# Two SAGE convolutions and a batch-normalised edge-message layer on five hand-synchronised engine programs

A Trainium2 kernel in raw Bass, reviewed for correctness before it was run.

## The reference

~~~python
import numpy as np
import jax
import jax.numpy as jnp
def _softmax(x, axis=-1):
    return jax.nn.softmax(x, axis=axis)
def _gelu(x):
    return jax.nn.gelu(x, approximate=True)
def _silu(x):
    return jax.nn.silu(x)
def _sigmoid(x):
    return jax.nn.sigmoid(x)
def _layernorm(x, axis=-1, eps=1e-05):
    m = jnp.mean(x, axis=axis, keepdims=True)
    v = jnp.var(x, axis=axis, keepdims=True)
    return (x - m) / jnp.sqrt(v + eps)
def _scatter_add(tgt, idx, src, axis=0):
    return tgt.at[idx].add(src)
def _segment_sum(src, seg, n):
    return jax.ops.segment_sum(src, seg, n)
kernel_name = 'mk_gnn_preln_d2_gnn_r8_7b52c6'
def setup_inputs(seed: int=0):
    np.random.seed(seed)
    _w = jnp.asarray
    def _rec_inputs():
        import jax
        import jax.numpy as jnp
        _gk = jax.random.key(seed)
        x = -0.000202 + 1 * jax.random.normal(jax.random.fold_in(_gk, 1), (6250, 128), jnp.float32)
        src = jax.random.randint(jax.random.fold_in(_gk, 2), (100000,), 0, 6250, jnp.int32)
        dst = jnp.minimum((6250 * jax.random.uniform(jax.random.fold_in(_gk, 3), (100000,)) ** 2.0).astype(jnp.int32), 49999)
        _o = jnp.argsort(dst, stable=True)
        src = src[_o]
        dst = dst[_o]
        edge_attr_128 = -4.21973e-05 + 0.999841 * jax.random.normal(jax.random.fold_in(_gk, 11), (100000, 128), jnp.float32)
        return (x, src, dst, edge_attr_128)
    x, src, dst, edge_attr_128 = _rec_inputs()
    def _L0_gnn_setup():
        import jax, jax.numpy as jnp
        import numpy as np
        N = 6250
        E = 100000
        F_IN = 128
        H = 128
        def _sage_conv(x, src, dst, W_nbr, W_root, b):
            msgs = x[src]
            summed = jax.ops.segment_sum(msgs, dst, num_segments=N)
            deg = jax.ops.segment_sum(jnp.ones((src.shape[0], 1), x.dtype), dst, num_segments=N)
            agg = summed / jnp.maximum(deg, 1.0)
            return agg @ W_nbr + x @ W_root + b
        key = jax.random.key(seed)
        ks = jax.random.split(key, 8)
        s = 1.0 / np.sqrt(F_IN)
        sh = 1.0 / np.sqrt(H)
        return {'x': jax.random.normal(ks[0], (N, F_IN), dtype=jnp.float32), 'edge_index': jax.random.randint(ks[1], (2, E), 0, N, dtype=jnp.int64), 'W1_nbr': jax.random.normal(ks[2], (F_IN, H), dtype=jnp.float32) * s, 'W1_root': jax.random.normal(ks[3], (F_IN, H), dtype=jnp.float32) * s, 'b1': jnp.zeros((H,), dtype=jnp.float32), 'W2_nbr': jax.random.normal(ks[4], (H, H), dtype=jnp.float32) * sh, 'W2_root': jax.random.normal(ks[5], (H, H), dtype=jnp.float32) * sh, 'b2': jnp.zeros((H,), dtype=jnp.float32)}
    _L0_gnn_all = _L0_gnn_setup()
    _L0_gnn_in = {k: v for k, v in _L0_gnn_all.items() if k in ('W1_nbr', 'W1_root', 'b1', 'W2_nbr', 'W2_root', 'b2')}
    del _L0_gnn_all
    def _L1_gnn_setup():
        import jax, jax.numpy as jnp
        import numpy as np
        BN_EPS = 1e-05
        key = jax.random.key(seed)
        k1, k2, k3, k4 = jax.random.split(key, 4)
        N, E, H, ED = (12500, 75000, 128, 128)
        node_feats = jax.random.normal(k1, (N, H), dtype=jnp.float32)
        edge_feats = jax.random.normal(k2, (E, ED), dtype=jnp.float32)
        W = jax.random.normal(k3, (2 * H, 2 * H + ED), dtype=jnp.float32) * 0.05
        b = jnp.zeros((2 * H,), dtype=jnp.float32)
        gamma = jnp.ones((2 * H,), dtype=jnp.float32)
        beta = jnp.zeros((2 * H,), dtype=jnp.float32)
        edge_index = jax.random.randint(k4, (2, E), 0, N, dtype=jnp.int64)
        return {'node_feats': node_feats, 'edge_feats': edge_feats, 'W': W, 'b': b, 'gamma': gamma, 'beta': beta, 'edge_index': edge_index}
    _L1_gnn_all = _L1_gnn_setup()
    _L1_gnn_in = {k: v for k, v in _L1_gnn_all.items() if k in ('W', 'b', 'gamma', 'beta')}
    del _L1_gnn_all
    return {'x': x, 'src': src, 'dst': dst, 'edge_attr_128': edge_attr_128, 'L0_gnn_W1_nbr': _L0_gnn_in['W1_nbr'], 'L0_gnn_W1_root': _L0_gnn_in['W1_root'], 'L0_gnn_b1': _L0_gnn_in['b1'], 'L0_gnn_W2_nbr': _L0_gnn_in['W2_nbr'], 'L0_gnn_W2_root': _L0_gnn_in['W2_root'], 'L0_gnn_b2': _L0_gnn_in['b2'], 'L1_gnn_W': _L1_gnn_in['W'], 'L1_gnn_b': _L1_gnn_in['b'], 'L1_gnn_gamma': _L1_gnn_in['gamma'], 'L1_gnn_beta': _L1_gnn_in['beta']}
def reference(x, src, dst, edge_attr_128, L0_gnn_W1_nbr, L0_gnn_W1_root, L0_gnn_b1, L0_gnn_W2_nbr, L0_gnn_W2_root, L0_gnn_b2, L1_gnn_W, L1_gnn_b, L1_gnn_gamma, L1_gnn_beta):
    import jax
    import jax.numpy as jnp
    def _L0_gnn_ref(x, edge_index, W1_nbr, W1_root, b1, W2_nbr, W2_root, b2):
        import jax, jax.numpy as jnp
        import numpy as np
        N = 6250
        E = 100000
        F_IN = 128
        H = 128
        def _sage_conv(x, src, dst, W_nbr, W_root, b):
            msgs = x[src]
            summed = jax.ops.segment_sum(msgs, dst, num_segments=N)
            deg = jax.ops.segment_sum(jnp.ones((src.shape[0], 1), x.dtype), dst, num_segments=N)
            agg = summed / jnp.maximum(deg, 1.0)
            return agg @ W_nbr + x @ W_root + b
        src, dst = (edge_index[0], edge_index[1])
        h = jax.nn.relu(_sage_conv(x, src, dst, W1_nbr, W1_root, b1))
        out = _sage_conv(h, src, dst, W2_nbr, W2_root, b2)
        return out
    def _L1_gnn_ref(node_feats, edge_feats, W, b, gamma, beta, edge_index):
        import jax, jax.numpy as jnp
        import numpy as np
        BN_EPS = 1e-05
        H = node_feats.shape[1]
        src = edge_index[0]
        dst = edge_index[1]
        z = jnp.concatenate([node_feats[src], node_feats[dst], edge_feats], axis=1)
        z = z @ W.T + b
        mean = jnp.mean(z, axis=0)
        var = jnp.mean(jnp.square(z - mean), axis=0)
        z = (z - mean) * jax.lax.rsqrt(var + BN_EPS) * gamma + beta
        msg = jax.nn.sigmoid(z[:, :H]) * jax.nn.softplus(z[:, H:])
        agg = jnp.zeros_like(node_feats).at[src].add(msg)
        return node_feats + agg
    edge_index = jnp.stack([src, dst])
    h = jnp.maximum(_layernorm(x, axis=-1), 0.0)
    x = x + _L0_gnn_ref(h, edge_index, L0_gnn_W1_nbr, L0_gnn_W1_root, L0_gnn_b1, L0_gnn_W2_nbr, L0_gnn_W2_root, L0_gnn_b2)
    h = jnp.maximum(_layernorm(x, axis=-1), 0.0)
    x = x + _L1_gnn_ref(h, edge_attr_128, L1_gnn_W, L1_gnn_b, L1_gnn_gamma, L1_gnn_beta, edge_index)
    return x
_drawn_inputs = setup_inputs
def setup_inputs(seed=0):
    import zlib
    import numpy as np
    out = dict(_drawn_inputs(seed))
    spreads = {'L0_gnn_b1': (0.0, 0.316),
     'L0_gnn_b2': (0.0, 0.305),
     'L1_gnn_b': (0.0, 0.8),
     'L1_gnn_gamma': (1.0, 0.2),
     'L1_gnn_beta': (0.0, 0.1)}
    factors = {}
    for name, (base, spread) in spreads.items():
        noise = np.random.default_rng([zlib.crc32(name.encode()), seed]).standard_normal(out[name].shape)
        drawn = base * np.exp(spread * noise) if base else spread * noise
        out[name] = jnp.asarray(drawn.astype(out[name].dtype))
    for name, factor in factors.items():
        out[name] = (out[name] * factor).astype(out[name].dtype)
    return out
~~~

## The kernel

A first version; none has passed the check yet.

The kernel runs the whole two-layer graph network in one launch with explicit semaphores. Edges are sorted by destination, so each group of 512 is aggregated by one-hot matmuls over the few 128-node windows it touches, with an extra column counting degrees. The edge layer projects nodes once, keeps the destination half in SBUF as three bf16 parts, gathers the source half, and gathers batch statistics in a first pass. A second pass forms the messages, merges repeated sources inside each 128-edge tile, and scatters them into four DRAM accumulators that are summed at the end.

~~~python
import concourse.bass as bass
from concourse import mybir
from contextlib import ExitStack
from types import SimpleNamespace
def build_gnn(nc, x, src_cols, dst_cols, src_rows, dst_rows, edge_t, w1n, w1r, w2n, w2r, b1, b2,
              wab, wc, lb, gamma_beta, out, edges):
    F32, BF16, I32, I16 = mybir.dt.float32, mybir.dt.bfloat16, mybir.dt.int32, mybir.dt.int16
    ALU = mybir.AluOpType
    ACT = mybir.ActivationFunctionType
    AX = mybir.AxisListType
    ds = bass.ds
    P = 128
    NP, F = x.shape
    NT = NP // P
    NB = 7
    NI = NT // NB
    GT = 4
    GE = GT * P
    NG = edge_t.shape[0]
    TILES = NG * GT
    E = edges
    SL = 4
    ITER = NG // SL
    H2 = 2 * F
    EPS = 1e-5
    assert NI * NB == NT and ITER * SL == NG and NG % 4 == 0
    HALF = NG // 2
    ctx = ExitStack()
    with ctx:
        def sb(name, shape, dt=F32):
            return ctx.enter_context(nc.sbuf_tensor(name, shape, dt))
        def dram(name, shape, dt=F32):
            return nc.dram_tensor(name, shape, dt).ap()
        def sem(name):
            return ctx.enter_context(nc.semaphore(name))
        h_tab = [dram("h0_tab", (NP, F)), dram("h1_tab", (NP, F))]
        p_tab = dram("p_tab", (NP, H2))
        z_tab = dram("z_tab", (NG, P, 2 * GE))
        acc_tab = [dram(f"acc{k}_tab", (NP + P, F)) for k in range(GT)]
        win_tab = dram("win_tab", (NG,), I32)
        src16_tab = dram("src16_tab", (NG, GE), I16)
        dst16_tab = dram("dst16_tab", (NG, GE), I16)
        X = sb("X", [P, NT, F])
        H = sb("H", [P, NT, F])
        Q = sb("Q", [P, 3, NT, H2], BF16)
        stats = sb("stats", [P, 2, NG, 6])
        src_i = sb("src_i", [P, TILES], I32)
        src_f = sb("src_f", [P, TILES])
        dst_f = sb("dst_f", [P, TILES])
        scat_i = sb("scat_i", [P, TILES], I32)
        W1N, W1R, W2N, W2R = (sb(n, [P, F]) for n in ("W1N", "W1R", "W2N", "W2R"))
        WAB = sb("WAB", [P, 2 * H2])
        WC = sb("WC", [P, H2])
        B1, B2 = sb("B1", [P, F]), sb("B2", [P, F])
        LB = sb("LB", [P, H2])
        GB = sb("GB", [P, 4])
        iota_i = sb("iota_i", [P, F], I32)
        iota = sb("iota", [P, F])
        lower = sb("lower", [P, F])
        ident = sb("ident", [P, F])
        win_i = sb("win_i", [P, 2, NT], I32)
        wneg = sb("wneg", [P, NT])
        wpos = sb("wpos", [P, NT])
        words = sb("words", [1, NG], I32)
        idx_slot = sb("idx_slot", [P, SL * GT], I32)
        small = sb("small", [P, 8, NB])
        bn = sb("bn", [P, 24])
        ARENA = 13000
        arena = sb("arena", [P, ARENA])
        def carve(at, *shape, dt=F32):
            n = 1
            for d in shape:
                n *= d
            w = n if dt in (F32, I32) else n // 2
            assert at + w <= ARENA, (at, w)
            v = arena[:, at:at + w]
            if dt != F32:
                v = v.bitcast(dt)
            if len(shape) == 2:
                v = v.rearrange("p (a b) -> p a b", a=shape[0])
            elif len(shape) == 3:
                v = v.rearrange("p (a b c) -> p a b c", a=shape[0], b=shape[1])
            return v, at + w
        AGG, a_agg = carve(0, NT, F + 1)
        rows, a = carve(a_agg, SL * GT, F + 1)
        onehot, a = carve(a, GT, P)
        s16, a = carve(a, 2, GE, dt=I16)
        junk, a = carve(a, P)
        cnt, a = carve(a, TILES)
        dr_i, b = carve(0, 2, GE, dt=I32)
        sr_i, b = carve(b, 2, GE, dt=I32)
        dr16, b = carve(b, 2, GE, dt=I16)
        sr16, b = carve(b, 2, GE, dt=I16)
        dst_i, b = carve(b, TILES, dt=I32)
        gmin, b = carve(b, 2)
        gmax, b = carve(b, 2)
        gmn_i, b = carve(b, 2, dt=I32)
        gmx_i, b = carve(b, 2, dt=I32)
        gw_i, b = carve(b, 2, dt=I32)
        assert b <= a_agg
        zero, _ = carve(a_agg, 10 * F)
        mean_s, a = carve(a_agg, NB, F)
        h_s, a = carve(a, NB, F)
        mean_t, a = carve(a, NB, F)
        h_t, a = carve(a, NB, F)
        o_s, a = carve(a, NB, F)
        xc, a = carve(a, NB, F)
        hq_s, a = carve(0, NB, F)
        hq_t, a = carve(a, NB, F)
        p_s, a = carve(a, NB, H2)
        q_s, a = carve(a, NB, H2)
        prow, a = carve(0, SL * GT, H2)
        ebuf, a = carve(a, 2, GE)
        d16, a = carve(a, 2, GE, dt=I16)
        oht, a = carve(a, GE, dt=BF16)
        zt, a = carve(a, 2, 2 * GE)
        zb, a = carve(a, 2, 2 * GE)
        zin, a = carve(0, 2, 2 * GE)
        s16b, a = carve(a, 2, GE, dt=I16)
        U, a = carve(a, 2, GE)
        R, a = carve(a, 2, GE)
        L, a = carve(a, 2, GE)
        msg_t, a = carve(a, 2, GE)
        msg, a = carve(a, 2, GE)
        same, a = carve(a, 2, GE)
        drow, a = carve(a, SL, GE)
        fin, a = carve(0, 2, GT, NB * F)
        PS = ctx.enter_context(nc.psum_tensor("PS", [P, 8, 512], F32))
        ps_agg = PS[:, 0, 0:F + 1]
        def banks(n):
            return PS[:, n:n + 2, :].rearrange("p a b -> p (a b)")[:, 0:NB * F]
        def bc(ap, n):
            return ap.unsqueeze(2).to_broadcast([ap.shape[0], ap.shape[1], n])
        def rep(ap, n):
            return ap.unsqueeze(1).to_broadcast([ap.shape[0], n, ap.shape[1]])
        def sems(stem, *names):
            return SimpleNamespace(**{n: sem(f"{stem}_{n}") for n in names})
        def ring(name, n):
            return [sem(f"{name}{k}") for k in range(n)]
        in_idx, in_x, in_w = sem("in_idx"), sem("in_x"), sem("in_w")
        iota_done, consts = sem("iota_done"), sem("consts")
        natural_ready = sem("natural_ready")
        natural_stored, words_in = sem("natural_stored"), sem("words_in")
        zero_ready, acc_zeroed = sem("zero_ready"), sem("acc_zeroed")
        chain = sem("dve_chain")
        ln = sems("ln", "step", "var", "root", "ready", "stored")
        conv = [sems(f"conv{c}", "onehot_ready", "sum_ready", "sum_added", "group_done", "finished")
                for c in range(2)]
        for c in range(2):
            conv[c].idx_ready = ring(f"conv{c}_idx_ready", SL)
            conv[c].rows_landed = ring(f"conv{c}_rows_landed", SL)
        s16_landed, counted = ring("s16_landed", 2), sem("counted")
        node = [sems(f"node{c}", "step", "mean_ready", "h_staged", "turned", "mean_t_ready", "h_t_ready",
                     "product", "var", "root", "ready", "stored") for c in range(2)]
        pq = sems("pq", "staged", "turned", "evicted", "product", "rest", "part", "p_ready", "p_stored")
        p1 = sems("pass1", "oht_ready", "oht_used", "evicted", "done", "z_ready", "z_free", "stats_done")
        p1.idx_ready, p1.rows_landed = ring("pass1_idx_ready", SL), ring("pass1_rows_landed", SL)
        p1.edges_landed, p1.z_stored = ring("pass1_edges_landed", 2), ring("pass1_z_stored", 2)
        norm = sems("norm", "step", "var", "root", "ready")
        p2 = sems("pass2", "act_step", "dve_step", "funcs_done", "same_ready", "msg_t_ready", "turned",
                  "msg_ready", "merged", "drow_ready")
        p2.z_in, p2.scattered = ring("pass2_z_in", 2), ring("pass2_scattered", GT)
        fin_in, fin_out, fin_step = ring("fin_in", 2), ring("fin_out", 2), sem("fin_step")
        def stepper(eng, s, base=0):
            n = [0]
            def step(ins):
                n[0] += 1
                ins.then_inc(s, 1)
                eng.wait_ge(s, base + n[0])
            step.n = n
            return step
        def windows(eng, g):
            word = nc.values_load(words[0:1, ds(g, 1)], engines=(eng.engine,), min_val=0,
                                  max_val=64 * (NT - 1) + NT - 1,
                                  skip_runtime_bounds_check_because="dst lies in the padded nodes")
            return eng.snap(word // 64), eng.snap(word % 64 + 1)
        def window(w):
            return nc.s_assert_within(w, 0, NT - 1,
                                      skip_runtime_bounds_check_because="dst lies in the padded nodes")
        def tick(eng, reg):
            eng.reg_add(reg, reg, 1)
            return eng.snap(reg, min_val=1, max_val=NG * NT)
        def rows_of(tab, i):
            return tab[ds(i * (NB * P), NB * P), :].rearrange("(j p) f -> p j f", p=P)
        def row16(tab, g):
            return tab[ds(g, 1), :].to_broadcast([P, GE])
        def square(tab, g):
            return tab[ds(g, 1)].rearrange("a p e -> (a p) e")
        block = ctx.enter_context(nc.Block())
        @block.sync
        def _(sp):
            sp.dma_start(dr_i[0:HALF], dst_rows.rearrange("(p c) e -> p c e", c=2)).then_inc(in_idx, 16)
            sp.dma_start(sr_i[0:HALF], src_rows.rearrange("(p c) e -> p c e", c=2)).then_inc(in_idx, 16)
            sp.dma_start(dst_i, dst_cols).then_inc(in_idx, 16)
            sp.dma_start(src_i[:], src_cols).then_inc(in_idx, 16)
            sp.dma_start(X[:], x.rearrange("(j p) f -> p j f", p=P)).then_inc(in_x, 16)
            for t, d in ((W1N, w1n), (W1R, w1r), (W2N, w2n), (W2R, w2r), (WC, wc), (WAB, wab),
                         (B1, b1.to_broadcast([P, F])), (B2, b2.to_broadcast([P, F])),
                         (LB, lb.to_broadcast([P, H2])), (GB, gamma_beta)):
                sp.dma_start(t[:], d).then_inc(in_w, 16)
            sp.wait_ge(natural_ready, 3)
            sp.dma_start(dst16_tab.rearrange("(p c) e -> p c e", c=2), dr16[0:HALF]).then_inc(natural_stored, 16)
            sp.dma_start(src16_tab.rearrange("(p c) e -> p c e", c=2), sr16[0:HALF]).then_inc(natural_stored, 16)
            sp.dma_start(win_tab.rearrange("(p c) -> p c", c=2), gw_i[0:HALF]).then_inc(natural_stored, 16)
            sp.wait_ge(natural_stored, 48)
            sp.dma_start(words[:], win_tab.rearrange("(a g) -> a g", a=1)).then_inc(words_in, 16)
            sp.wait_ge(zero_ready, 1)
            for k in range(1, GT):
                sp.dma_start(acc_tab[k].rearrange("(p r c) f -> p r (c f)", p=P, c=10),
                             rep(zero, 5)).then_inc(acc_zeroed, 16)
            sp.dma_start(acc_tab[0][NP:NP + P, :], zero[:, 0:F]).then_inc(acc_zeroed, 16)
            with sp.Fori(0, NI) as i:
                sp.wait_ge(ln.ready, i + 1)
                sp.dma_start(rows_of(h_tab[0], i), H[:, ds(i * NB, NB), :]).then_inc(ln.stored, 16)
            with sp.Fori(0, NG // 2) as i:
                for q in range(2):
                    sp.wait_ge(counted, i * (2 * GT) + (q + 1) * GT)
                    sp.dma_start(s16[:, q, :], row16(src16_tab, i * 2 + q)).then_inc(s16_landed[q], 16)
            for c, tab, src in ((0, h_tab[1], H), (1, acc_tab[0], X)):
                with sp.Fori(0, NI) as i:
                    sp.wait_ge(node[c].ready, i + 1)
                    sp.dma_start(rows_of(tab, i), src[:, ds(i * NB, NB), :]).then_inc(node[c].stored, 16)
            with sp.Fori(0, NI) as i:
                sp.wait_ge(pq.p_ready, i + 1)
                sp.dma_start(rows_of(p_tab, i), p_s).then_inc(pq.p_stored, 16)
            def load_edges(g, q):
                sp.dma_start(ebuf[:, q, :], square(edge_t, g)).then_inc(p1.edges_landed[q], 16)
                sp.dma_start(d16[:, q, :], row16(dst16_tab, g)).then_inc(p1.edges_landed[q], 16)
            def store_z(g, q):
                sp.wait_ge(p1.z_ready, g + 3)
                sp.dma_start(square(z_tab, g), zb[:, q, :]).then_inc(p1.z_stored[q], 16)
            sp.wait_ge(pq.p_stored, 16 * NI)
            sp.wait_ge(pq.part, 3 * NI)
            sp.sem_inc(p1.z_free, 2)
            load_edges(0, 0)
            load_edges(1, 1)
            for g in range(2):
                store_z(g, g)
                sp.wait_ge(p1.done, g + SL + 1)
                load_edges(g + 2, g)
            with sp.Fori(1, NG // 2 - 1) as i:
                for q in range(2):
                    g = i * 2 + q
                    sp.wait_ge(p1.z_stored[q], i * 16)
                    sp.sem_inc(p1.z_free, 1)
                    store_z(g, q)
                    sp.wait_ge(p1.done, g + SL + 1)
                    load_edges(g + 2, q)
            for q in range(2):
                sp.wait_ge(p1.z_stored[q], 16 * (NG // 2 - 1))
                sp.sem_inc(p1.z_free, 1)
                store_z(NG - 2 + q, q)
            for q in range(2):
                sp.wait_ge(p1.z_stored[q], 16 * (NG // 2))
            sp.wait_ge(norm.ready, 1)
            with sp.Fori(0, NG // 2) as i:
                for q in range(2):
                    g = i * 2 + q
                    sp.wait_ge(p2.funcs_done, g + 1)
                    sp.wait_ge(p2.same_ready, g + 1)
                    sp.dma_start(zin[:, q, :], square(z_tab, g)).then_inc(p2.z_in[q], 16)
                    sp.dma_start(s16b[:, q, :], row16(src16_tab, g)).then_inc(p2.z_in[q], 16)
            def store_out(i):
                q = i % 2
                sp.wait_ge(fin_step, 3 * (i + 1))
                sp.dma_start(rows_of(out, i), fin[:, q, 0, :].rearrange("p (j f) -> p j f", f=F)
                             ).then_inc(fin_out[q], 16)
            for k in range(GT):
                sp.wait_ge(p2.scattered[k], 16 * NG)
            for i in range(NI):
                q = i % 2
                if i >= 2:
                    sp.wait_ge(fin_out[q], 16 * (i // 2))
                for k in range(GT):
                    sp.dma_start(fin[:, q, k, :].rearrange("p (j f) -> p j f", f=F),
                                 rows_of(acc_tab[k], i)).then_inc(fin_in[q], 16)
                if i >= 1:
                    store_out(i - 1)
            store_out(NI - 1)
            sp.wait_ge(fin_out[0], 16 * ((NI + 1) // 2))
            sp.wait_ge(fin_out[1], 16 * (NI // 2))
        @block.gpsimd
        def _(pool):
            nc.gpsimd.iota(iota_i[:], pattern=[[1, F]], base=0, channel_multiplier=0).then_inc(iota_done, 1)
            nc.gpsimd.iota(win_i[:, 0, :], pattern=[[-P, NT]], base=0, channel_multiplier=0).then_inc(iota_done, 1)
            nc.gpsimd.iota(win_i[:, 1, :], pattern=[[P, NT]], base=0, channel_multiplier=1).then_inc(iota_done, 1)
            def gather_all(k, table, buf, width):
                with pool.Fori(0, ITER) as i:
                    for s in range(SL):
                        pool.wait_ge(k.idx_ready[s], i + 1)
                        for t in range(s * GT, s * GT + GT):
                            nc.gpsimd.indirect_dma_start(buf[:, t, 0:width], None, table,
                                                         bass.IndirectOffsetOnAxis(idx_slot[:, t:t + 1], 0)
                                                         ).then_inc(k.rows_landed[s], 16)
            pool.wait_ge(ln.stored, 16 * NI)
            gather_all(conv[0], h_tab[0], rows, F)
            pool.wait_ge(node[0].stored, 16 * NI)
            gather_all(conv[1], h_tab[1], rows, F)
            pool.wait_ge(pq.p_stored, 16 * NI)
            gather_all(p1, p_tab, prow, H2)
            def scatter(g, s, first=False):
                pool.wait_ge(p2.drow_ready, g + 3)
                for k in range(GT):
                    if not first:
                        pool.wait_ge(p2.scattered[k], g * 16)
                    t = s * GT + k
                    nc.gpsimd.indirect_dma_start(acc_tab[k], bass.IndirectOffsetOnAxis(idx_slot[:, t:t + 1], 0),
                                                 drow[:, s, k * F:(k + 1) * F], None,
                                                 compute_op=ALU.add).then_inc(p2.scattered[k], 16)
            pool.wait_ge(acc_zeroed, 16 * GT)
            pool.wait_ge(node[1].stored, 16 * NI)
            for s in range(SL):
                scatter(s, s, first=s == 0)
            with pool.Fori(1, ITER) as i:
                for s in range(SL):
                    scatter(i * SL + s, s)
        @block.scalar
        def _(act):
            act.wait_ge(in_idx, 64)
            def put_idx(table, g, s, signal):
                return nc.scalar.copy(idx_slot[:, s * GT:(s + 1) * GT], table[:, ds(g * GT, GT)]).then_inc(signal, 1)
            with act.Fori(0, NI) as i:
                act.wait_ge(ln.var, i + 1)
                nc.scalar.activation(small[:, 3, :], small[:, 2, :], ACT.Sqrt).then_inc(ln.root, 1)
            for c in range(2):
                k, n = conv[c], node[c]
                for s in range(SL):
                    put_idx(src_i, s, s, k.idx_ready[s])
                with act.Fori(0, ITER - 1) as i:
                    for s in range(SL):
                        g = i * SL + s
                        act.wait_ge(k.group_done, g + 1)
                        put_idx(src_i, g + SL, s, k.idx_ready[s])
                act.wait_ge(k.group_done, NG)
                act.wait_ge(k.finished, 1)
                with act.Fori(0, NI) as i:
                    nc.scalar.copy(h_s, H[:, ds(i * NB, NB), :]).then_inc(n.h_staged, 1)
                    act.wait_ge(n.turned, i + 1)
                    nc.scalar.copy(h_t.rearrange("p a b -> p (a b)"), banks(2)).then_inc(n.h_t_ready, 1)
                    if c == 1:
                        act.wait_ge(n.var, i + 1)
                        nc.scalar.activation(small[:, 3, :], small[:, 2, :], ACT.Sqrt).then_inc(n.root, 1)
            act.wait_ge(node[1].ready, NI)
            def pq_group(i, first=False):
                nc.scalar.copy(hq_s, H[:, ds(i * NB, NB), :]).then_inc(pq.staged, 1)
                act.wait_ge(pq.product, i + 1)
                if not first:
                    act.wait_ge(pq.p_stored, i * 16)
                nc.scalar.copy(p_s, PS[:, 0:NB, 0:H2]).then_inc(pq.p_ready, 1)
                for j in range(3):
                    act.wait_ge(pq.rest, i * 3 + j + 1)
                    nc.scalar.copy(Q[:, j, ds(i * NB, NB), :], q_s).then_inc(pq.part, 1)
            pq_group(0, first=True)
            with act.Fori(1, NI) as i:
                pq_group(i)
            def evict(g, q):
                act.wait_ge(p1.done, g + SL + 1)
                act.wait_ge(p1.z_ready, g + 1)
                nc.scalar.copy(zt[:, q, :], PS[:, 2 * q:2 * q + 2, :].rearrange("p a b -> p (a b)")
                               ).then_inc(p1.evicted, 1)
            act.wait_ge(pq.p_stored, 16 * NI)
            act.sem_inc(p1.evicted, 2)
            for s in range(SL):
                put_idx(src_i, s, s, p1.idx_ready[s])
            with act.Fori(0, ITER - 1) as i:
                for s in range(SL):
                    g = i * SL + s
                    evict(g, s % 2)
                    put_idx(src_i, g + SL, s, p1.idx_ready[s])
            for s in range(SL):
                evict(NG - SL + s, s % 2)
            act.wait_ge(norm.var, 1)
            nc.scalar.activation(bn[:, 6:8], bn[:, 4:6], ACT.Sqrt).then_inc(norm.root, 1)
            def funcs(g, q, n):
                act.wait_ge(p2.z_in[q], n * 32 + 32)
                act.wait_ge(p2.msg_t_ready, g + 1)
                za, zc = zin[:, q, 0:GE], zin[:, q, GE:2 * GE]
                nc.scalar.activation(U[:, q, :], za, ACT.Exp, scale=bn[:, 12:13], bias=bn[:, 13:14]
                                     ).then_inc(p2.act_step, 1)
                nc.scalar.activation(L[:, q, :], zc, ACT.Abs, scale=bn[:, 9:10], bias=bn[:, 11:12]
                                     ).then_inc(p2.act_step, 1)
                nc.scalar.activation(R[:, q, :], zc, ACT.Relu, scale=bn[:, 9:10], bias=bn[:, 11:12]
                                     ).then_inc(p2.act_step, 1)
                act.wait_ge(p2.act_step, g * 4 + 2)
                nc.scalar.activation(L[:, q, :], L[:, q, :], ACT.Exp, scale=-1.0).then_inc(p2.act_step, 1)
                act.wait_ge(p2.act_step, g * 4 + 4)
                nc.scalar.activation(L[:, q, :], L[:, q, :], ACT.Ln, bias=1.0).then_inc(p2.funcs_done, 1)
            def drain_rows(g, s, first=False):
                act.wait_ge(p2.merged, g + 3)
                if not first:
                    for k in range(GT):
                        act.wait_ge(p2.scattered[k], g * 16 - 16 * (SL - 1))
                nc.scalar.copy(drow[:, s, :], PS[:, 4 + s % 2, :])
                put_idx(scat_i, g, s, p2.drow_ready)
            act.wait_ge(norm.ready, 1)
            act.sem_inc(p2.funcs_done, 2)
            act.sem_inc(p2.drow_ready, 2)
            for g in range(SL):
                funcs(g, g % 2, g // 2)
                if g >= 2:
                    drain_rows(g - 2, g - 2, first=True)
            for g in range(SL, 2 * SL):
                funcs(g, g % 2, g // 2)
                drain_rows(g - 2, (g - 2) % SL, first=g - 2 < SL)
            with act.Fori(2, ITER) as i:
                for s in range(SL):
                    g = i * SL + s
                    funcs(g, s % 2, i * 2 + s // 2)
                    drain_rows(g - 2, (s - 2) % SL)
            for g in (NG - 2, NG - 1):
                drain_rows(g, g % SL)
        @block.vector
        def _(dve):
            v = nc.vector
            step = stepper(dve, chain)
            dve.wait_ge(iota_done, 3)
            step(v.tensor_copy(iota[:], iota_i[:]))
            step(v.tensor_copy(wneg[:], win_i[:, 0, :]))
            step(v.tensor_copy(wpos[:], win_i[:, 1, :]))
            step(v.tensor_scalar(ident[:], iota[:], wpos[:, 0:1], None, ALU.is_equal))
            v.tensor_scalar(lower[:], iota[:], wpos[:, 0:1], None, ALU.is_lt).then_inc(consts, 1)
            v.memset(zero, 0.0).then_inc(zero_ready, 1)
            dve.wait_ge(in_idx, 64)
            d, s_ = dr_i[0:HALF], sr_i[0:HALF]
            v.tensor_copy(dr16[0:HALF], d).then_inc(natural_ready, 1)
            v.tensor_copy(sr16[0:HALF], s_).then_inc(natural_ready, 1)
            step(v.tensor_reduce(gmn_i[0:HALF], d, AX.X, ALU.min))
            step(v.tensor_reduce(gmx_i[0:HALF], d, AX.X, ALU.max))
            step(v.tensor_scalar(gmn_i[0:HALF], gmn_i[0:HALF], 7, None, ALU.logical_shift_right))
            step(v.tensor_scalar(gmx_i[0:HALF], gmx_i[0:HALF], 7, None, ALU.logical_shift_right))
            v.scalar_tensor_tensor(gw_i[0:HALF], gmn_i[0:HALF], 64.0, gmx_i[0:HALF], ALU.mult, ALU.add
                                   ).then_inc(natural_ready, 1)
            step(v.tensor_copy(src_f[:], src_i[:]))
            step(v.tensor_copy(dst_f[:], dst_i))
            def inverse_root(step, var, root, inv, tmp):
                step(v.reciprocal(inv, root))
                step(v.tensor_tensor(tmp, inv, inv, ALU.mult))
                step(v.tensor_tensor(tmp, tmp, var, ALU.mult))
                step(v.tensor_scalar(tmp, tmp, -0.5, 1.5, ALU.mult, ALU.add))
                step(v.tensor_tensor(inv, inv, tmp, ALU.mult))
            def layer_norm(i, step, var_ready, root, out_h):
                xs = X[:, ds(i * NB, NB), :]
                step(v.tensor_reduce(small[:, 0, :], xs, AX.X, ALU.add))
                step(v.tensor_scalar(small[:, 1, :], small[:, 0, :], -1.0 / F, None, ALU.mult))
                step(v.tensor_tensor(xc, xs, bc(small[:, 1, :], F), ALU.add))
                step(v.tensor_tensor(o_s, xc, xc, ALU.mult))
                step(v.tensor_reduce(small[:, 0, :], o_s, AX.X, ALU.add))
                v.tensor_scalar(small[:, 2, :], small[:, 0, :], 1.0 / F, EPS, ALU.mult, ALU.add
                                ).then_inc(var_ready, 1)
                dve.wait_ge(root, i + 1)
                inverse_root(step, small[:, 2, :], small[:, 3, :], small[:, 4, :], small[:, 5, :])
                return v.scalar_tensor_tensor(out_h, xc, 0.0, bc(small[:, 4, :], F), ALU.max, ALU.mult)
            dve.wait_ge(in_x, 16)
            dve.wait_ge(acc_zeroed, 16 * GT)
            LN_STEPS = 10
            with dve.Fori(0, NI) as i:
                st = stepper(dve, ln.step, i * LN_STEPS)
                layer_norm(i, st, ln.var, ln.root, H[:, ds(i * NB, NB), :]).then_inc(ln.ready, 1)
                dve.wait_ge(ln.ready, i + 1)
                assert st.n[0] == LN_STEPS
            def sum_by_window(k, g, pair):
                lo, hi = windows(dve, g)
                with dve.Fori(lo, hi) as w:
                    n, w = tick(dve, pair), window(w)
                    v.scalar_tensor_tensor(onehot, bc(dst_f[:, ds(g * GT, GT)], P), wneg[:, ds(w, 1)],
                                           rep(iota[:], GT), ALU.add, ALU.is_equal).then_inc(k.onehot_ready, 1)
                    dve.wait_ge(k.sum_ready, n)
                    dve.wait_ge(k.sum_added, n)
                    a = AGG[:, ds(w, 1), :].rearrange("p a b -> p (a b)")
                    v.tensor_tensor(a, a, ps_agg, ALU.add).then_inc(k.sum_added, 1)
            def count_repeats(g, q, n):
                dve.wait_ge(s16_landed[q], n * 16 + 16)
                for k in range(GT):
                    dve.wait_ge(counted, g * GT + 2 * GT + k)
                    v.scalar_tensor_tensor(junk, s16[:, q, k * P:(k + 1) * P], src_f[:, ds(g * GT + k, 1)],
                                           lower[:], ALU.is_equal, ALU.mult,
                                           accum_out=cnt[:, ds(g * GT + k, 1)]).then_inc(counted, 1)
            dve.wait_ge(natural_stored, 48)
            dve.wait_ge(words_in, 16)
            NODE_STEPS = [3, 15]
            for c in range(2):
                k, n = conv[c], node[c]
                v.memset(AGG, 0.0).then_inc(k.sum_added, 1)
                step(v.memset(rows[:, :, F:F + 1], 1.0))
                pair = dve.alloc_register(f"dve_pair{c}")
                dve.reg_mov(pair, 0)
                if c == 0:
                    dve.sem_inc(counted, 2 * GT)
                with dve.Fori(0, NG // 2) as i:
                    for q in range(2):
                        sum_by_window(k, i * 2 + q, pair)
                        if c == 0:
                            count_repeats(i * 2 + q, q, i)
                dve.wait_ge(k.group_done, NG)
                dve.wait_ge(k.sum_added, tick(dve, pair))
                if c == 0:
                    dve.wait_ge(counted, (NG + 2) * GT)
                    big, _ = carve(a_agg, TILES)
                    step(v.tensor_scalar(bn[:, 0:1], wpos[:, 0:1], float(NP), None, ALU.add))
                    step(v.tensor_scalar(big, src_f[:], -1.0, bn[:, 0:1], ALU.mult, ALU.add))
                    step(v.tensor_scalar(cnt, cnt, 0.0, None, ALU.is_gt))
                    step(v.tensor_tensor(big, big, cnt, ALU.mult))
                    step(v.tensor_tensor(scat_i[:], big, src_f[:], ALU.add))
                dve.sem_inc(k.finished, 1)
                with dve.Fori(0, NI) as i:
                    st = stepper(dve, n.step, i * NODE_STEPS[c])
                    deg = AGG[:, ds(i * NB, NB), F:F + 1].rearrange("p a b -> p (a b)")
                    st(v.tensor_scalar(small[:, 6, :], deg, 1.0, None, ALU.max))
                    st(v.reciprocal(small[:, 7, :], small[:, 6, :]))
                    v.tensor_tensor(mean_s, AGG[:, ds(i * NB, NB), 0:F], bc(small[:, 7, :], F), ALU.mult
                                    ).then_inc(n.mean_ready, 1)
                    dve.wait_ge(n.turned, i + 1)
                    v.tensor_copy(mean_t.rearrange("p a b -> p (a b)"), banks(0)).then_inc(n.mean_t_ready, 1)
                    dve.wait_ge(n.product, i + 1)
                    hs, xs = H[:, ds(i * NB, NB), :], X[:, ds(i * NB, NB), :]
                    product = banks(4).rearrange("p (a b) -> p a b", b=F)
                    st(v.tensor_tensor(o_s, product, rep((B1 if c == 0 else B2)[:], NB), ALU.add))
                    if c == 0:
                        v.tensor_scalar(hs, o_s, 0.0, None, ALU.max).then_inc(n.ready, 1)
                    else:
                        st(v.tensor_tensor(xs, xs, o_s, ALU.add))
                        st(layer_norm(i, st, n.var, n.root, hs))
                        v.tensor_tensor(xs, xs, hs, ALU.add).then_inc(n.ready, 1)
                    dve.wait_ge(n.ready, i + 1)
                    assert st.n[0] == NODE_STEPS[c], st.n
            with dve.Fori(0, NI) as i:
                dve.wait_ge(pq.turned, i + 1)
                v.tensor_copy(hq_t.rearrange("p a b -> p (a b)"), banks(0)).then_inc(pq.evicted, 1)
                dve.wait_ge(pq.product, i + 1)
                v.tensor_tensor(q_s, PS[:, 0:NB, H2:2 * H2], rep(LB[:], NB), ALU.add).then_inc(pq.rest, 1)
                for j in range(2):
                    dve.wait_ge(pq.part, i * 3 + j + 1)
                    v.tensor_tensor(q_s, q_s, Q[:, j, ds(i * NB, NB), :], ALU.subtract).then_inc(pq.rest, 1)
                dve.wait_ge(pq.part, i * 3 + 3)
            def onehot_by_window(g, q, n, pair):
                lo, hi = windows(dve, g)
                dve.wait_ge(p1.edges_landed[q], n * 32 + 32)
                with dve.Fori(lo, hi) as w:
                    m, w = tick(dve, pair), window(w)
                    dve.wait_ge(p1.oht_used, m)
                    v.tensor_scalar(oht, d16[:, q, :], wpos[:, ds(w, 1)], None, ALU.is_equal
                                    ).then_inc(p1.oht_ready, 1)
            def finish_z(g, q, valid=GE):
                dve.wait_ge(p1.evicted, g + 3)
                dve.wait_ge(p1.z_free, g + 1)
                dve.wait_ge(p1.stats_done, g + 1)
                v.tensor_tensor(zb[:, q, :], zt[:, q, :], PS[:, 4 + 2 * q:6 + 2 * q, :].rearrange("p a b -> p (a b)"),
                                ALU.add).then_inc(p1.z_ready, 1)
                dve.wait_ge(p1.z_ready, g + 3)
                for h in range(2):
                    ins = v.bn_stats(stats[:, h, ds(g, 1), :].rearrange("p a b -> p (a b)"),
                                     zb[:, q, h * GE:h * GE + valid])
                ins.then_inc(p1.stats_done, 1)
            dve.wait_ge(pq.p_stored, 16 * NI)
            dve.sem_inc(p1.z_ready, 2)
            dve.sem_inc(p1.stats_done, 2)
            pair = dve.alloc_register("dve_pair2")
            dve.reg_mov(pair, 0)
            onehot_by_window(0, 0, 0, pair)
            with dve.Fori(0, NG // 2 - 1) as i:
                onehot_by_window(i * 2 + 1, 1, i, pair)
                finish_z(i * 2, 0)
                onehot_by_window(i * 2 + 2, 0, i + 1, pair)
                finish_z(i * 2 + 1, 1)
            onehot_by_window(NG - 1, 1, NG // 2 - 1, pair)
            finish_z(NG - 2, 0)
            finish_z(NG - 1, 1, valid=E - (NG - 1) * GE)
            dve.wait_ge(p1.stats_done, NG + 2)
            nst = stepper(dve, norm.step)
            for h in range(2):
                nst(v.bn_aggr(bn[:, 2 * h:2 * h + 2], stats[:, h].rearrange("p a b -> p (a b)")))
            mv = bn[:, 0:4].rearrange("p (h k) -> p k h", k=2)
            v.tensor_scalar(bn[:, 4:6], mv[:, 1, :], EPS, None, ALU.add).then_inc(norm.var, 1)
            dve.wait_ge(norm.root, 1)
            inverse_root(nst, bn[:, 4:6], bn[:, 6:8], bn[:, 14:16], bn[:, 16:18])
            nst(v.tensor_tensor(bn[:, 8:10], bn[:, 14:16], GB[:, 0:2], ALU.mult))
            nst(v.tensor_tensor(bn[:, 18:20], mv[:, 0, :], bn[:, 8:10], ALU.mult))
            nst(v.tensor_tensor(bn[:, 10:12], GB[:, 2:4], bn[:, 18:20], ALU.subtract))
            nst(v.tensor_scalar(bn[:, 12:13], bn[:, 8:9], -1.0, None, ALU.mult))
            v.tensor_scalar(bn[:, 13:14], bn[:, 10:11], -1.0, None, ALU.mult).then_inc(norm.ready, 1)
            def messages(g, q, n):
                dve.wait_ge(p2.z_in[q], n * 32 + 32)
                dve.wait_ge(p2.merged, g + 1)
                v.tensor_tensor(same[:, q, :].rearrange("p (a b) -> p a b", b=P),
                                s16b[:, q, :].rearrange("p (a b) -> p a b", b=P),
                                bc(src_f[:, ds(g * GT, GT)], P), ALU.is_equal).then_inc(p2.same_ready, 1)
                dve.wait_ge(p2.funcs_done, g + 3)
                st = stepper(dve, p2.dve_step, g * 3)
                st(v.tensor_scalar(U[:, q, :], U[:, q, :], 3.0e38, 1.0, ALU.min, ALU.add))
                st(v.reciprocal(U[:, q, :], U[:, q, :]))
                st(v.tensor_tensor(R[:, q, :], R[:, q, :], L[:, q, :], ALU.add))
                dve.wait_ge(p2.turned, g + 1)
                v.tensor_tensor(msg_t[:, q, :], U[:, q, :], R[:, q, :], ALU.mult).then_inc(p2.msg_t_ready, 1)
            def take_msg(g, q):
                dve.wait_ge(p2.turned, g + 3)
                dve.wait_ge(p2.merged, g + 1)
                v.tensor_copy(msg[:, q, :], PS[:, 2 + q, :]).then_inc(p2.msg_ready, 1)
            dve.wait_ge(norm.ready, 1)
            dve.sem_inc(p2.same_ready, 2)
            dve.sem_inc(p2.msg_t_ready, 2)
            dve.sem_inc(p2.msg_ready, 2)
            messages(0, 0, 0)
            with dve.Fori(0, NG // 2 - 1) as i:
                messages(i * 2 + 1, 1, i)
                take_msg(i * 2, 0)
                messages(i * 2 + 2, 0, i + 1)
                take_msg(i * 2 + 1, 1)
            messages(NG - 1, 1, NG // 2 - 1)
            take_msg(NG - 2, 0)
            take_msg(NG - 1, 1)
            for i in range(NI):
                q = i % 2
                st = stepper(dve, fin_step, 3 * i)
                dve.wait_ge(fin_in[q], 16 * GT * (i // 2 + 1))
                st(v.tensor_tensor(fin[:, q, 0, :], fin[:, q, 0, :], fin[:, q, 1, :], ALU.add))
                st(v.tensor_tensor(fin[:, q, 2, :], fin[:, q, 2, :], fin[:, q, 3, :], ALU.add))
                st(v.tensor_tensor(fin[:, q, 0, :], fin[:, q, 0, :], fin[:, q, 2, :], ALU.add))
        @block.tensor
        def _(pe):
            mm, turn = nc.tensor.matmul, nc.tensor.transpose
            pe.wait_ge(consts, 1)
            pe.wait_ge(in_w, 160)
            pe.wait_ge(words_in, 16)
            def place(b, j):
                return PS[:, b + j // 4, (j % 4) * F:(j % 4 + 1) * F]
            for c in range(2):
                k, n = conv[c], node[c]
                pair = pe.alloc_register(f"pe_pair{c}")
                pe.reg_mov(pair, 0)
                with pe.Fori(0, ITER) as i:
                    for s in range(SL):
                        lo, hi = windows(pe, i * SL + s)
                        pe.wait_ge(k.rows_landed[s], i * (16 * GT) + 16 * GT)
                        with pe.Fori(lo, hi):
                            m = tick(pe, pair)
                            pe.wait_ge(k.onehot_ready, m)
                            pe.wait_ge(k.sum_added, m)
                            for t in range(GT):
                                ins = mm(ps_agg, onehot[:, t, :], rows[:, s * GT + t, :],
                                         start=t == 0, stop=t == GT - 1)
                            ins.then_inc(k.sum_ready, 1)
                        pe.drain().then_inc(k.group_done, 1)
                wn, wr = (W1N, W1R) if c == 0 else (W2N, W2R)
                with pe.Fori(0, NI) as i:
                    pe.wait_ge(n.mean_ready, i + 1)
                    for j in range(NB):
                        turn(place(0, j), mean_s[:, j, :], ident[:])
                    pe.wait_ge(n.h_staged, i + 1)
                    for j in range(NB):
                        ins = turn(place(2, j), h_s[:, j, :], ident[:])
                    ins.then_inc(n.turned, 1)
                    pe.wait_ge(n.mean_t_ready, i + 1)
                    pe.wait_ge(n.h_t_ready, i + 1)
                    for j in range(NB):
                        mm(place(4, j), mean_t[:, j, :], wn[:], start=True, stop=False)
                        ins = mm(place(4, j), h_t[:, j, :], wr[:], start=False, stop=True)
                    ins.then_inc(n.product, 1)
            def pq_group(i, first=False):
                pe.wait_ge(pq.staged, i + 1)
                if not first:
                    pe.wait_ge(pq.p_ready, i)
                    pe.wait_ge(pq.rest, i * 3)
                for j in range(NB):
                    ins = turn(place(0, j), hq_s[:, j, :], ident[:])
                ins.then_inc(pq.turned, 1)
                pe.wait_ge(pq.evicted, i + 1)
                for j in range(NB):
                    ins = mm(PS[:, j, :], hq_t[:, j, :], WAB[:], start=True, stop=True)
                ins.then_inc(pq.product, 1)
            pq_group(0, first=True)
            with pe.Fori(1, NI) as i:
                pq_group(i)
            pe.wait_ge(pq.part, 3 * NI)
            pe.wait_ge(pq.p_ready, NI)
            pe.sem_inc(p1.done, SL)
            pe.sem_inc(p1.oht_used, 1)
            pair = pe.alloc_register("pe_pair2")
            pe.reg_mov(pair, 0)
            with pe.Fori(0, ITER) as i:
                for s in range(SL):
                    g, q, n = i * SL + s, s % 2, i * 2 + s // 2
                    lo, hi = windows(pe, g)
                    pe.wait_ge(p1.edges_landed[q], n * 32 + 32)
                    pe.wait_ge(p1.evicted, g + 1)
                    for h in range(2):
                        mm(PS[:, 2 * q + h, :], WC[:, h * F:(h + 1) * F], ebuf[:, q, :], start=True, stop=False,
                           skip_group_check=True)
                    with pe.Fori(lo, hi) as w:
                        m, w = tick(pe, pair), window(w)
                        pe.wait_ge(p1.oht_ready, m)
                        for h in range(2):
                            for j in range(3):
                                part = Q[:, j, ds(w, 1), h * F:(h + 1) * F].rearrange("p a b -> p (a b)")
                                ins = mm(PS[:, 2 * q + h, :], part, oht, start=False, stop=True,
                                         skip_group_check=True)
                        ins.then_inc(p1.oht_used, 1)
                    pe.wait_ge(p1.rows_landed[s], i * (16 * GT) + 16 * GT)
                    pe.wait_ge(p1.z_ready, g + 1)
                    for t in range(GT):
                        for h in range(2):
                            ins = turn(PS[:, 4 + 2 * q + h, t * P:(t + 1) * P],
                                       prow[:, s * GT + t, h * F:(h + 1) * F], ident[:])
                    ins.then_inc(p1.done, 1)
            def turn_msg(g, q):
                pe.wait_ge(p2.msg_t_ready, g + 3)
                pe.wait_ge(p2.msg_ready, g + 1)
                for t in range(GT):
                    ins = turn(PS[:, 2 + q, t * P:(t + 1) * P], msg_t[:, q, t * P:(t + 1) * P], ident[:])
                ins.then_inc(p2.turned, 1)
            def merge(g, q):
                pe.wait_ge(p2.msg_ready, g + 3)
                pe.wait_ge(p2.same_ready, g + 3)
                pe.wait_ge(p2.drow_ready, g + 1)
                for t in range(GT):
                    c = slice(t * P, (t + 1) * P)
                    ins = mm(PS[:, 4 + q, c], same[:, q, c], msg[:, q, c], start=True, stop=True)
                ins.then_inc(p2.merged, 1)
            pe.wait_ge(norm.ready, 1)
            pe.sem_inc(p2.turned, 2)
            pe.sem_inc(p2.merged, 2)
            turn_msg(0, 0)
            with pe.Fori(0, NG // 2 - 1) as i:
                turn_msg(i * 2 + 1, 1)
                merge(i * 2, 0)
                turn_msg(i * 2 + 2, 0)
                merge(i * 2 + 1, 1)
            turn_msg(NG - 1, 1)
            merge(NG - 2, 0)
            merge(NG - 1, 1)
def kernel(x, src, dst, edge_attr_128, L0_gnn_W1_nbr, L0_gnn_W1_root, L0_gnn_b1, L0_gnn_W2_nbr,
           L0_gnn_W2_root, L0_gnn_b2, L1_gnn_W, L1_gnn_b, L1_gnn_gamma, L1_gnn_beta):
    import numpy as np
    import concourse.bacc as bacc
    from concourse import mybir
    from concourse.bass_utils import run_bass_kernel_spmd
    P, GE = 128, 512
    N, F = x.shape
    E = src.shape[0]
    NP = -(-N // P) * P
    NG = -(-E // GE)
    EP = NG * GE
    def c(a):
        return np.ascontiguousarray(np.asarray(a))
    def padded(a, n, fill):
        a = np.asarray(a)
        return np.concatenate([a, np.full((n - a.shape[0],) + a.shape[1:], fill, a.dtype)])
    sp, dp = padded(src, EP, N), padded(dst, EP, N)
    wt = np.asarray(L1_gnn_W).T
    arrays = {
        "x": padded(x, NP, 0),
        "src_cols": c(sp.reshape(EP // P, P).T), "dst_cols": c(dp.reshape(EP // P, P).T),
        "src_rows": sp.reshape(NG, GE), "dst_rows": dp.reshape(NG, GE),
        "edge_t": c(padded(edge_attr_128, EP, 0).reshape(NG, GE, F).transpose(0, 2, 1)),
        "w1n": c(L0_gnn_W1_nbr), "w1r": c(L0_gnn_W1_root), "w2n": c(L0_gnn_W2_nbr), "w2r": c(L0_gnn_W2_root),
        "b1": c(L0_gnn_b1).reshape(1, F), "b2": c(L0_gnn_b2).reshape(1, F),
        "wab": c(np.concatenate([wt[0:F], wt[F:2 * F]], axis=1)), "wc": c(wt[2 * F:3 * F]),
        "lb": c(L1_gnn_b).reshape(1, 2 * F),
        "gamma_beta": c(np.concatenate([np.asarray(L1_gnn_gamma).reshape(2, F).T,
                                        np.asarray(L1_gnn_beta).reshape(2, F).T], axis=1)),
    }
    nc = bacc.Bacc("TRN2", target_bir_lowering=False, num_devices=1)
    args = {n: nc.dram_tensor(f"in_{n}", a.shape, mybir.dt.from_np(a.dtype), kind="ExternalInput").ap()
            for n, a in arrays.items()}
    out = nc.dram_tensor("out", (NP, F), mybir.dt.float32, kind="ExternalOutput").ap()
    build_gnn(nc, edges=E, out=out, **args)
    r = run_bass_kernel_spmd(nc, [{f"in_{n}": a for n, a in arrays.items()}], core_ids=[0])
    return r.results[0]["out"][0:N]
~~~

## The check

The check is the build for the chip, then a run in the instruction-level simulator with its race detector on. The run must end, and the outputs must be finite and agree with the reference within bounds. The ways it can end:

A. it passes
B. a data race: two accesses to the same memory (SBUF, PSUM or DRAM) that nothing orders, a PSUM bank conflict among them
C. a semaphore race: a wait that different increments can meet, or an increment or clear that is not ordered with a wait and can change what the wait sees
D. deadlock or hang: instructions wait on each other for ever, whether the build finds the cycle, the simulator stops, or the run times out
E. NaN or inf turns up in an output or on the way
F. wrong values: finite, but they differ from the reference by more than the check allows
G. a read of memory that was never written or still holds another tile's data, or an access out of bounds
H. the build refuses the kernel: no space, an operand or instruction that the hardware rules do not allow, or a check of the builder such as low-precision accumulation
I. the chip stops the program with an error

## The review, before the run

Sizes: NP=6272, NT=49, NI=7, NG=196, ITER=49, TILES=784. SBUF comes to about 210.7 kB per partition against roughly 213 kB usable. The arena's largest view ends at 11697 of 13000 words. About 120 semaphores are allocated, and PSUM is exactly full. It fits, narrowly.

**Convolutions.** `sum_added` starts at 1 from the AGG memset, so pair n waits for n-1 additions. That protects both AGG and bank 0. `onehot` is rewritten only after `sum_ready`. `group_done` sits on a drain, and ACT refills `idx_slot` only after it, so `rows` and the indices are not reused in flight. Four gathers share `rows_landed[s]`, but PE waits for the full 64 per trip. `counted` ends at 8+784=792, which equals `(NG + 2) * GT`. `lower` has no direct DVE wait, but PE waits on `consts` before the first `sum_ready`.

**Arena overlays.** `zero` under `rows` is closed by `acc_zeroed`. The index staging under AGG is closed by `natural_stored`. For the second convolution, `rows` over `mean_s` is closed by `node[0].stored`, and its ones column is set again. `ebuf` and `prow` over `q_s` are closed by `pq.part`, or by the ACT order before `idx_ready`.

**Node phase.** The step counts are 3 and 15, as asserted. ACT reads banks 2-3, DVE reads banks 0-1 and then 4-5, and PE waits for both evictions. Safe.

**Projection (pq).** This place deserves the least trust. PE writes seven full banks with `mm(PS[:, j, :], hq_t[:, j, :], WAB[:], ...)` and signals `pq.product` once. ACT waits `pq.product, i + 1`, plus `p_stored` on later trips, then runs `nc.scalar.copy(p_s, PS[:, 0:NB, 0:H2])`. DVE waits the same `pq.product, i + 1` and runs `v.tensor_tensor(q_s, PS[:, 0:NB, H2:2 * H2], ...)`.

Nothing orders these two reads. `p_ready` is waited on by SP and PE, never by DVE. `rest` is waited on by ACT only after its copy is issued.

The columns are disjoint, but each bank j from 0 to 6 is read by both engines on all partitions. On trip 0 both are released by the same increment. The Trainium skill's PSUM page counts two engines in one bank and quadrant as a collision even when both only read and the columns differ. Every other phase gives ACT and DVE separate banks. If the detector tracks banks, it reports here. If it only looks for overlapping bytes with a write, this passes unnoticed.

**Pass 1.** `evicted` seeded at 2, `done` at 4, `z_ready` at 2 and `z_free` at 2 give two-deep buffering. DVE runs onehot(g+1) before finish(g). Edges g+1 need only store g-1, so there is no cycle. Banks 2q and 2q+1 go to ACT, and 4+2q and 5+2q to DVE. The `oht_used` seed of 1 protects the single `oht`. The last group uses 160 valid edges: 195*512+160=100000.

**Pass 2.** `act_step` takes 4 increments per group and `dve_step` takes 3, matching their bases. `funcs`, `messages`, `turn_msg`, `merge` and `drain_rows`, traced through groups 0 to 4, make progress. `drow` reuse waits for scattered count g-3. Each accumulator has one scatter in flight. Repeats go to unique rows NP+p, so indices within a scatter are distinct.

**Tail.** `fin` slots wait for `fin_out`. Final counts are 64 and 48, matching four and three stores.

**Values.** Padded edges use node 6250, which lies in the padded table and is cut off. Softplus and sigmoid are in stable forms, and the three-part bf16 split keeps Q near fp32. Weight order, transposes and window mapping agree with the reference. Every tile is written before it is read.

Remaining doubts are builder rules: int32 ACT copies, register-bounded loops and `accum_out`.

A 0.27, B 0.49, C 0.04, D 0.04, E 0.01, F 0.04, G 0.02, H 0.07, I 0.02

Forecast: B

## The result

The version failed with a data race.

~~~text
PsumBankConflict: PSUM bank conflict (core 0): Activation READ(PS) and the earlier DVE READ(PS) both use PSUM bank 0, partitions 0-31, and nothing orders them: the earlier instruction is DVE instruction #2045 and engine Activation is only synchronized with DVE instructions through #2044. Two engines may not access one 2048-byte PSUM bank within the same 32-partition quadrant at the same time, reads included and whether or not their bytes overlap (here partitions 0-127 on DVE and 0-127 on Activation): the bank is one single-ported RAM per partition and the hardware does not arbitrate. On trn2 the NEFF runs to completion and NRT reports TRAINIUM_NC_ERROR_TYPE_PSUM_COLLISION (NRT_EXEC_COMPLETED_WITH_ERR, code 1004), a colliding read can return corrupted data and a colliding Activation or DVE write is mostly dropped; measured for every pairing of a PE write, an Activation read or write and a DVE read or write in one block, clean across quadrants and across banks. Order the two with a semaphore wait, or put them on different banks. (neuron-cc's scheduler fences such pairs, in a pass concourse does not run; Tile serializes the accesses to each PSUM bank.)
Prior Instruction I-1938 : DVE TensorTensor wait:S[pq_product]>=R[DVE_tmp_1933] out=[dt.float32@arena_set+3584:[[13000, 128], [1, 1792]]] in=[dt.float32@PS_set+256:[[4096, 128], [512, 7], [1, 256]], dt.float32@LB_set:[[256, 128], [0, 7], [1, 256]]] op=AluOpType.add  update:S[pq_rest]++1
Current Instruction I-913 : ACT TensorCopy wait:S[pq_product]>=1 out=[dt.float32@arena_set+1792:[[13000, 128], [1, 1792]]] in=[dt.float32@PS_set:[[4096, 128], [512, 7], [1, 256]]]  update:S[pq_p_ready]++1
~~~

## The repair

A later version passed the same check. Against the failing version:

~~~diff
--- before.py
+++ after.py
@@ -129,6 +129,8 @@
         ps_agg = PS[:, 0, 0:F + 1]
         def banks(n):
             return PS[:, n:n + 2, :].rearrange("p a b -> p (a b)")[:, 0:NB * F]
+        def wide(n):
+            return PS[:, n:n + 4, :].rearrange("p a b -> p (a b)")[:, 0:NB * H2]
         def bc(ap, n):
             return ap.unsqueeze(2).to_broadcast([ap.shape[0], ap.shape[1], n])
         def rep(ap, n):
@@ -142,6 +144,7 @@
         natural_ready = sem("natural_ready")
         natural_stored, words_in = sem("natural_stored"), sem("words_in")
         zero_ready, acc_zeroed = sem("zero_ready"), sem("acc_zeroed")
+        wait_done = sem("wait_done")
         chain = sem("dve_chain")
         ln = sems("ln", "step", "var", "root", "ready", "stored")
         conv = [sems(f"conv{c}", "onehot_ready", "sum_ready", "sum_added", "group_done", "finished")
@@ -288,6 +291,7 @@
                 with pool.Fori(0, ITER) as i:
                     for s in range(SL):
                         pool.wait_ge(k.idx_ready[s], i + 1)
+                        pool.sem_inc(wait_done, 1)
                         for t in range(s * GT, s * GT + GT):
                             nc.gpsimd.indirect_dma_start(buf[:, t, 0:width], None, table,
                                                          bass.IndirectOffsetOnAxis(idx_slot[:, t:t + 1], 0)
@@ -303,6 +307,7 @@
                 for k in range(GT):
                     if not first:
                         pool.wait_ge(p2.scattered[k], g * 16)
+                    pool.sem_inc(wait_done, 1)
                     t = s * GT + k
                     nc.gpsimd.indirect_dma_start(acc_tab[k], bass.IndirectOffsetOnAxis(idx_slot[:, t:t + 1], 0),
                                                  drow[:, s, k * F:(k + 1) * F], None,
@@ -346,7 +351,7 @@
                 act.wait_ge(pq.product, i + 1)
                 if not first:
                     act.wait_ge(pq.p_stored, i * 16)
-                nc.scalar.copy(p_s, PS[:, 0:NB, 0:H2]).then_inc(pq.p_ready, 1)
+                nc.scalar.copy(p_s.rearrange("p a b -> p (a b)"), wide(0)).then_inc(pq.p_ready, 1)
                 for j in range(3):
                     act.wait_ge(pq.rest, i * 3 + j + 1)
                     nc.scalar.copy(Q[:, j, ds(i * NB, NB), :], q_s).then_inc(pq.part, 1)
@@ -440,6 +445,7 @@
                 step(v.tensor_tensor(inv, inv, tmp, ALU.mult))
             def layer_norm(i, step, var_ready, root, out_h):
                 xs = X[:, ds(i * NB, NB), :]
+                dve.sem_inc(wait_done, 1)
                 step(v.tensor_reduce(small[:, 0, :], xs, AX.X, ALU.add))
                 step(v.tensor_scalar(small[:, 1, :], small[:, 0, :], -1.0 / F, None, ALU.mult))
                 step(v.tensor_tensor(xc, xs, bc(small[:, 1, :], F), ALU.add))
@@ -527,7 +533,8 @@
                 dve.wait_ge(pq.turned, i + 1)
                 v.tensor_copy(hq_t.rearrange("p a b -> p (a b)"), banks(0)).then_inc(pq.evicted, 1)
                 dve.wait_ge(pq.product, i + 1)
-                v.tensor_tensor(q_s, PS[:, 0:NB, H2:2 * H2], rep(LB[:], NB), ALU.add).then_inc(pq.rest, 1)
+                v.tensor_tensor(q_s, wide(4).rearrange("p (a b) -> p a b", b=H2), rep(LB[:], NB), ALU.add
+                                ).then_inc(pq.rest, 1)
                 for j in range(2):
                     dve.wait_ge(pq.part, i * 3 + j + 1)
                     v.tensor_tensor(q_s, q_s, Q[:, j, ds(i * NB, NB), :], ALU.subtract).then_inc(pq.rest, 1)
@@ -664,8 +671,10 @@
                     ins = turn(place(0, j), hq_s[:, j, :], ident[:])
                 ins.then_inc(pq.turned, 1)
                 pe.wait_ge(pq.evicted, i + 1)
-                for j in range(NB):
-                    ins = mm(PS[:, j, :], hq_t[:, j, :], WAB[:], start=True, stop=True)
+                for b in (0, 4):
+                    for j in range(NB):
+                        ins = mm(PS[:, b + j // 2, (j % 2) * H2:(j % 2 + 1) * H2], hq_t[:, j, :],
+                                 WAB[:, b // 4 * H2:(b // 4 + 1) * H2], start=True, stop=True)
                 ins.then_inc(pq.product, 1)
             pq_group(0, first=True)
             with pe.Fori(1, NI) as i:
~~~

## Which parts matter

Each of these was run through the same check:

- only the part of the repair at lines 132 to 132 (from `def bc(ap, n):`) of the failing version: failed with a data race, as before
- only the part of the repair at lines 145 to 145 (from `chain = sem("dve_chain")`) of the failing version: failed with a data race, as before
- the repair without its part at lines 291 to 306 (from `for t in range(s * GT, s * GT + GT):`) of the failing version: passed the check
- the repair without its part at lines 349 to 349 (from `nc.scalar.copy(p_s, PS[:, 0:NB, 0:H2]).then_inc(pq.p_ready, 1)`) of the failing version: failed with a data race, as before
- the repair without its part at lines 443 to 443 (from `step(v.tensor_reduce(small[:, 0, :], xs, AX.X, ALU.add))`) of the failing version: passed the check
- the repair without its part at lines 530 to 668 (from `v.tensor_tensor(q_s, PS[:, 0:NB, H2:2 * H2], rep(LB[:], NB), ALU.add).`) of the failing version: failed with a data race, as before

## Why

The fault is in the projection phase. PE fills seven full banks per trip with `ins = mm(PS[:, j, :], hq_t[:, j, :], WAB[:], start=True, stop=True)`. Bank j then holds the source half in columns 0-255 and the destination half in columns 256-511. One increment of `pq.product` announces all seven.

Two engines act on that increment. ACT runs `nc.scalar.copy(p_s, PS[:, 0:NB, 0:H2]).then_inc(pq.p_ready, 1)`. DVE runs `v.tensor_tensor(q_s, PS[:, 0:NB, H2:2 * H2], rep(LB[:], NB), ALU.add).then_inc(pq.rest, 1)`. Each reads banks 0 to 6 on all 128 partitions. DVE never waits for `pq.p_ready`, and ACT waits for `pq.rest` only after its copy.

The message names this pair. Its ACT copy has the literal wait `S[pq_product]>=1`, so it is the copy in `pq_group(0, first=True)`. The DVE add must then be on trip 0 too: before leaving trip 0 DVE waits for `pq.part, i * 3 + 3`, which ACT raises only after that copy.

ACT is ordered after DVE's eviction into `hq_t` through `pq.evicted`, PE and `pq.product`. The add comes next in DVE's program. That agrees with "only synchronized with DVE instructions through #2044" against #2045. The columns are disjoint and both accesses are reads, but the rule is per bank and quadrant, and bank 0, partitions 0-31, is the first clash reported.

The repair changes which bank holds which half. PE now issues two matmuls per j: the first half of `WAB` goes to banks 0-3 and the second to banks 4-7, two 256-column results per bank. Seven results take 1792 of the 2048 columns in four banks. ACT reads `wide(0)` and DVE reads `wide(4)`, so they share no bank and need no mutual order. PE's existing waits on `pq.p_ready` and `pq.rest` before the next trip still guard reuse. This cures the conflict; it does not hide it.

The runs bear this out. Without the ACT part the check failed with a data race as before: by the code, ACT would still read banks 0-6 while DVE reads 4-7, meeting in 4-6. Without the DVE and PE parts it failed likewise: DVE would still read banks 0-6 against ACT's 0-3. The helper `wide` alone failed, as expected, since nothing then uses it, but the other parts need it by name.

The `wait_done` semaphore has nothing to do with this fault. Nothing waits on it. Its declaration alone failed, and the repair passed without the pool increments and, separately, without the increment in `layer_norm`. Removing all of its uses together was not run.

A smaller cure might be `dve.wait_ge(pq.p_ready, i + 1)` before DVE's add, keeping the old layout and running the two reads one after the other; not run. The full messages of the part runs are not shown, so which bank each reported is not settled. The purpose of `wait_done` is not settled either.

## On a chip

Yes, if the two reads overlap in time, which is likely because on trip 0 one increment releases both. The Trainium skill's PSUM page measured VectorE and ScalarE reads in one bank and quadrant on trn2, disjoint columns included, as raising `PSUM_COLLISION` (status 1004) with colliding readers mostly getting wrong data, and here that data would go into `p_tab` and `Q`. No chip run of this kernel is shown.

## The review in hindsight

The review was right, on letter and place. The deciding step was to list every wait between the two readers of one PE result: "Nothing orders these two reads." It then applied the bank rule to reads in disjoint columns, "each bank j from 0 to 6 is read by both engines on all partitions", instead of stopping at the disjoint columns. The tool names the same two instructions.

One weakness remains. The chance of 0.27 for a pass seems to rest on the thought that a detector which "only looks for overlapping bytes with a write" would miss it. The check description names a PSUM bank conflict among the data races, and the skill's rule includes reads against reads, so that doubt deserved less weight.

## What to carry to other kernels

When one PE result feeds two engines, list which PSUM banks and quadrants each consumer touches, not which columns. Two readers on different engines released by the same semaphore need separate banks, separate quadrants or a wait between them, even if neither writes and their bytes do not overlap. Where two matrices are joined into one wide matmul, its output halves share a bank; splitting the matmul so that each consumer owns its banks removed the conflict here and left the `pq` semaphores as they were.
